# A change to a kernel

A Trainium2 kernel in raw Bass. Each change is traced through the code before it is run; then its result is given, and at the end why.

## The inputs

From the reference program:

~~~python
kernel_name = 'mk_adaln_ffn_d2_seqx_r8_970bf7'
~~~

The reference program's inputs, by name, type and shape:

~~~text
x: float32 [2, 512, 128]
cond_1024: float32 [2, 128]
itok_BxS_2_50255: int32 [2, 512]
L0_cond_weight: float32 [128, 128]
L0_ffn_w1: float32 [512, 128]
L0_ffn_conv_w: float32 [512, 1, 3]
L0_ffn_conv_b: float32 [512]
L0_ffn_w2: float32 [128, 512]
L1_cond_time_maa_k: float32 [128]
L1_cond_time_maa_r: float32 [128]
L1_cond_w_recept: float32 [128, 128]
L1_cond_w_key: float32 [16, 128, 256]
L1_cond_w_value: float32 [16, 256, 128]
L1_ffn_gamma_x: float32 [128]
L1_ffn_gamma_slot: float32 [128]
L1_ffn_slot_embeds: float32 [8, 64, 128]
L1_ffn_w1: float32 [128, 512]
L1_ffn_w2: float32 [512, 128]
~~~

## The kernel

This version passes the check below. Parts that the changes do not touch are left out, as marked.

~~~python
import concourse.bass as bass
from concourse import mybir
from contextlib import ExitStack
def adaln_ffn_depth2_kernel(
    nc: bass.Bass,
    x: bass.AP,
    cond: bass.AP,
    token_ids: bass.AP,
    l0_cond_w: bass.AP,
    l0_w1: bass.AP,
    l0_conv_w: bass.AP,
    l0_conv_b: bass.AP,
    l0_w2: bass.AP,
    maa_k: bass.AP,
    maa_r: bass.AP,
    w_recept: bass.AP,
    w_key: bass.AP,
    w_value: bass.AP,
    gamma_x: bass.AP,
    gamma_slot: bass.AP,
    slot_embeds: bass.AP,
    l1_w1: bass.AP,
    l1_w2: bass.AP,
    out: bass.AP,
):
# ... lines 26 to 29 left out
    ALU = mybir.AluOpType
    ACT = mybir.ActivationFunctionType
    X = mybir.AxisListType.X
    P = 128
    B, S, D = x.shape
    H = l0_w1.shape[0]
    E, _, F = w_key.shape
    NS = slot_embeds.shape[0] * slot_embeds.shape[1]
    F1 = l1_w1.shape[1]
    N = B * S
    C = max(4, N // E)
    T = N // P
    TB = S // P
    HC = H // P
    FC = F // P
    JS = NS // P
    KF = F1 // P
    EPT = P // C
    J = N // P
    HALF = S
    NH = N // HALF
    PAIRS = T // 2
    NCH = B * HC
    QUAD = HALF // (FC * C)
    NQ = E // QUAD
    NL = B * (JS + TB)
    assert D == P and S == 512 and N == E * C and EPT == 2 and JS == 4 and TB == 4 and B == 2 and HC == 4
    MAGIC = 12582912.0
    NOWHERE = 4096.0
    IN_SCALE = float(D) ** -0.5
    HASH = 5099 % E
    ctx = ExitStack()
    with ctx:
        def sb(name, shape, dt=fp32):
            return ctx.enter_context(nc.sbuf_tensor(name, shape, dt))
        def sem(name):
            return ctx.enter_context(nc.semaphore(name))
# ... lines 67 to 94 left out
        magic = sb("magic", [P, 2])
# ... lines 96 to 102 left out
        x1 = sb("x1", [P, T, D])
        xqf = sb("xqf", [P, T, D])
        xqh = sb("xqh", [P, B, S], fp32r)
        xql = sb("xql", [P, B, S], fp32r)
        stat = sb("stat", [P, 12, T])
# ... lines 108 to 110 left out
        wq1T = sb("wq1T", [P, H], fp32r)
# ... lines 112 to 125 left out
        NP = 4
# ... lines 127 to 150 left out
        seTl = sb("seTl", [P, NS], fp32r)
        rowsum = sb("rowsum", [P, 3, NL])
        PR = NQ * QUAD * FC * C // S
        prob = hsq[:, :, :, :, :].rearrange("p q a c n -> p (q a c n)").rearrange("p (r n) -> p r n", r=PR)
# ... lines 155 to 161 left out
        ps = ctx.enter_context(nc.psum_tensor("ps", [P, 8 * 512], fp32))
        def one_hot(t):
            return perm[:, t, :] if t < NP else permT[:, t, :]
        def bank(k):
            return ps[:, 512 * k:512 * k + 512]
# ... lines 167 to 181 left out
        v_in = sem("v_in")
        const_ready = sem("const_ready")
        mod_ops = sem("mod_ops")
        dsum_ready = sem("dsum_ready")
# ... lines 186 to 190 left out
        drms_ready = sem("drms_ready")
        dcol_ready = sem("dcol_ready")
        dvec_ready = sem("dvec_ready")
        xT0_ready = sem("xT0_ready")
        xTs_ready = sem("xTs_ready")
        modl_ready = sem("modl_ready")
        x1_ready = sem("x1_ready")
        w1abs_ready = sem("w1abs_ready")
        w2abs_ready = sem("w2abs_ready")
        wsum_ready = sem("wsum_ready")
        beta_ready = sem("beta_ready")
        w1t_ready = sem("w1t_ready")
        w2t_ready = sem("w2t_ready")
        w1T_ready = sem("w1T_ready")
        w2T_ready = sem("w2T_ready")
        wq1_ready = sem("wq1_ready")
        wq2_ready = sem("wq2_ready")
        xstat = sem("xstat")
        cwb_ready = sem("cwb_ready")
        table_in = sem("table_in")
        xround = sem("xround")
        xq_ready = sem("xq_ready")
        xqT_ready = sem("xqT_ready")
        xqh_ready = sem("xqh_ready")
        xql_ready = sem("xql_ready")
        h_ready = sem("h_ready")
        centre_ready = sem("centre_ready")
        taps_done = sem("taps_done")
        g_ready = sem("g_ready")
        gT_ready = sem("gT_ready")
        hstat = sem("hstat")
        hround_ready = sem("hround_ready")
        hqT_ready = sem("hqT_ready")
        hq_ready = sem("hq_ready")
        o_ready = sem("o_ready")
        xn_ready = sem("xn_ready")
        xnT_ready = sem("xnT_ready")
        xT_ready = sem("xT_ready")
        edge_ready = sem("edge_ready")
        dx_ready = sem("dx_ready")
        xk_ready = sem("xk_ready")
        xr_ready = sem("xr_ready")
        xkT_ready = sem("xkT_ready")
# ... lines 234 to 276 left out
        logit_ready = sem("logit_ready")
        max_ready = sem("max_ready")
# ... lines 279 to 295 left out
        NCONST = 12
        GROUPS = [(t, 2) for t in range(0, T - 2, 2)] + [(T - 2, 1), (T - 1, 1)]
        GROUP_OF = [n for n, (_, count) in enumerate(GROUPS) for _ in range(count)]
        def group_ending(t):
            return GROUP_OF[t] if 0 <= t < T and sum(GROUPS[GROUP_OF[t]]) == t + 1 else None
        def columns_of(n):
            first, count = GROUPS[n]
            return first // TB, slice(P * (first % TB), P * (first % TB + count))
        def in_ring(first, count):
            return slice(P * (first % 4), P * (first % 4 + count))
        STEPS = T + 7
        def h_bank(k):
            return bank((2, 3, 0, 1)[k % 4])
        TURNS = []
# ... lines 310 to 320 left out
        EMPTIED = {"G": hround_ready, "Q": hq_ready, "O": xn_ready, "N": xT_ready, "K": xkl_ready,
                   "S": seT_ready, "W": wrTs_ready}
        FOUR = TURNS.index(("G", 4))
        RING = [4 + n % 4 if n < FOUR else (2, 3, 4, 5, 6, 7)[(n - FOUR) % 6] for n in range(len(TURNS))]
        TURNS += [("S", 0), ("W", 0)]
        RING += [2, 3]
        def tail_bank(kind, n):
            return bank(RING[TURNS.index((kind, n))])
        def wait_tail_bank(pe, kind, n):
            at = TURNS.index((kind, n))
            earlier = [m for m in range(at) if RING[m] == RING[at]]
            if earlier:
                before, m = TURNS[earlier[-1]]
                pe.wait_ge(EMPTIED[before], m + 1)
            else:
                pe.wait_ge(*{4: (xql_ready, B), 5: (wq1_ready, 1), 6: (wq2_ready, 1), 7: (slotrow_ready, NH),
                             2: (taps_done, 2 * NCH), 3: (taps_done, 2 * NCH)}[RING[at]])
        def mix_bank(t):
            return bank((4, 5, 7)[t % 3])[:, 0:D]
        def is_dispatch(u):
            return u % (JS + TB) < JS
        def n_dispatch(u):
            return JS * (u // (JS + TB)) + min(u % (JS + TB) + 1, JS)
        def n_combine(u):
            return u + 1 - n_dispatch(u)
        LAG = 3
# ... lines 347 to 374 left out
        def _(pool):
            pool.memset(ones[:, :], 1.0).then_inc(const_ready, 1)
            pool.memset(ident[:, :], 0.0).then_inc(const_ready, 1)
            pool.memset(upper[:, :], 1.0).then_inc(const_ready, 1)
            pool.wait_ge(const_ready, 3)
            pool.affine_select(out=ident[:, :], in_=ident[:, :], compare_op=ALU.not_equal, fill=1.0,
                               base=0, pattern=[[-1, P]], channel_multiplier=1).then_inc(const_ready, 1)
            pool.affine_select(out=upper[:, :], in_=upper[:, :], compare_op=ALU.is_ge, fill=0.0,
                               base=0, pattern=[[1, P]], channel_multiplier=-1).then_inc(const_ready, 1)
            pool.memset(onesb[:, :], 1.0).then_inc(const_ready, 1)
            pool.iota(iota_e[:, :], pattern=[[1, E]], base=0, channel_multiplier=0,
                      allow_small_or_imprecise_dtypes=True).then_inc(const_ready, 1)
            pool.memset(magic[:, 0:1], MAGIC).then_inc(const_ready, 1)
            pool.memset(magic[:, 1:2], -MAGIC).then_inc(const_ready, 1)
            pool.memset(neghalf[:, :], -0.5).then_inc(const_ready, 1)
            pool.iota(slot_id[:, :], pattern=[[P, J]], base=0, channel_multiplier=1,
                      allow_small_or_imprecise_dtypes=True).then_inc(const_ready, 1)
            pool.iota(iota_s[:, :], pattern=[[1, N]], base=0, channel_multiplier=0,
                      allow_small_or_imprecise_dtypes=True).then_inc(const_ready, 1)
            pool.wait_ge(dcol_ready, 1)
            pool.wait_ge(const_ready, 10)
            pool.tensor_tensor(dcol[:, 1, :], dcol[:, 0, :], neghalf[:, 0:B], ALU.pow).then_inc(drms_ready, 1)
            pool.tensor_copy(onesr[:, :], ones[:, :]).then_inc(onesr_ready, 1)
            pool.wait_ge(slot_ready, 1)
            pool.wait_ge(const_ready, NCONST)
            pool.tensor_tensor(diag[:, :, :], ident[:, :].unsqueeze(1).to_broadcast([P, T, P]),
                               route[:, 3, :].unsqueeze(2).to_broadcast([P, T, P]), ALU.mult).then_inc(diag_ready, 1)
            for t in range(T):
                pool.tensor_scalar(one_hot(t), iota_s[:, :], route[:, 3, t:t + 1], None, ALU.is_equal)\
                    .then_inc(perm_ready, 1)
            pool.wait_ge(sestat, 2)
            pool.tensor_tensor(rowsum[:, 2, 0:JS], stat[:, 10, 0:JS], neghalf[:, 0:JS], ALU.pow).then_inc(serms, 1)
            pool.wait_ge(slotrow_ready, NH)
            for j in range(J):
                if j >= NP:
                    pool.wait_ge(disp_added, j + 1)
                pool.tensor_scalar(permT[:, j, :], slotrow[:, :], slot_id[:, j:j + 1], None, ALU.is_equal)\
                    .then_inc(permT_ready, 1)
            for b in range(B):
                pool.wait_ge(zclip_ready, b + 1)
                for t in range(TB * b, TB * b + TB, 2):
                    pool.tensor_tensor(stat[:, 9, t:t + 2], stat[:, 8, t:t + 2], neghalf[:, 0:2], ALU.pow)\
                        .then_inc(zrms_ready, 1)
        @block.scalar
        def _(act):
            act.dma_start(crows[:, :], cond).then_inc(cond_in, 16)
            act.dma_start(w0[:, :], l0_cond_w).then_inc(w0_in, 16)
            act.dma_start(ids[:, :], token_ids.rearrange("b (t p) -> (b t) p", p=P)).then_inc(ids_in, 16)
            act.wait_ge(const_ready, 1)
            act.activation(spare[:, 0:1], ones[:, 0:1], ACT.Silu).then_inc(table_in, 1)
            act.wait_ge(xT0_ready, 1)
            act.wait_ge(mod_ops, 2)
            act.activation(xTs[:, 0, :], bank(0), ACT.Copy, scale=ys[:, 0, 0:1]).then_inc(xTs_ready, 1)
            act.wait_ge(drow_ready, 1)
            act.activation(dvec[:, :, :].rearrange("p b d -> p (b d)"), bank(2)[:, 0:B * D], ACT.Copy)\
                .then_inc(dvec_ready, 1)
            act.wait_ge(w2_in, 16)
            act.activation(w2t[:, :], w2_sb[:, :], ACT.Abs, accum_out=beta[:, 1:2]).then_inc(w2abs_ready, 1)
            act.wait_ge(const_ready, 9)
            act.wait_ge(beta_ready, 2)
            act.activation(w1t[:, :, :].rearrange("p c d -> p (c d)"), w1_sb[:, :, :].rearrange("p c d -> p (c d)"),
                           ACT.Identity, bias=magic[:, 0:1], scale=beta[:, 6:7]).then_inc(w1t_ready, 1)
            def take_xq_hi(b):
                act.wait_ge(xqT_ready, b + 1)
                act.activation(xqh[:, b, :], bank((0, 4)[b]), ACT.Copy).then_inc(xqh_ready, 1)
            take_xq_hi(0)
            def round_w2():
                act.wait_ge(beta_ready, 4)
                act.activation(w2t[:, :], w2_sb[:, :], ACT.Identity, bias=magic[:, 0:1], scale=beta[:, 7:8])\
                    .then_inc(w2t_ready, 1)
            def take_w2():
                act.wait_ge(w2T_ready, 1)
                act.activation(wq2T[:, :, :], bank(6).rearrange("p (c d) -> p c d", c=HC), ACT.Identity,
                               bias=magic[:, 1:2]).then_inc(wq2_ready, 1)
            def slot_rows(half):
                act.wait_ge(row_ready, half + 1)
                act.activation(slotrow[:, HALF * half:HALF * half + HALF], bank(7), ACT.Copy)\
                    .then_inc(slotrow_ready, 1)
            def centre_tap(k):
                c = k % HC
                act.wait_ge(h_ready, k + 1)
                if k == 0:
                    act.wait_ge(vcols_ready, 1)
                    act.wait_ge(cwb_ready, 1)
                if k >= 4:
                    act.wait_ge(g_ready, k - 3)
                act.activation(conv4[k % 4], h_bank(k), ACT.Identity, bias=cb[:, c:c + 1],
                               scale=cwb[:, c, 1:2]).then_inc(centre_ready, 1)
            def silu(k):
                act.wait_ge(taps_done, 2 * (k + 1))
                act.activation(g[:, k // HC, k % HC, :], conv4[k % 4], ACT.Silu).then_inc(g_ready, 1)
            def round_hidden(t):
                act.wait_ge(gT_ready, t + 1)
                act.wait_ge(hstat, 4 * t + 3)
                if t >= 2:
                    act.wait_ge(hqT_ready, t - 1)
                act.activation(hr2[:, t % 2, :], tail_bank("G", t), ACT.Identity, bias=magic[:, 0:1],
                               scale=stat[:, 5, t:t + 1]).then_inc(hround_ready, 1)
            def take_hidden(t):
                act.wait_ge(hqT_ready, t + 1)
                if t >= 2:
                    act.wait_ge(o_ready, t - 1)
                act.activation(hq[:, t % 2, :, :], tail_bank("Q", t).rearrange("p (c n) -> p c n", c=HC),
                               ACT.Identity, bias=magic[:, 1:2]).then_inc(hq_ready, 1)
            def take_xT(n):
                b, c = columns_of(n)
                act.wait_ge(xnT_ready, n + 1)
                act.activation(xT[:, b, 1 + c.start:1 + c.stop], tail_bank("N", n)[:, 0:c.stop - c.start], ACT.Copy)\
                    .then_inc(xT_ready, 1)
            def take_xk_hi(n):
                w, own = P * GROUPS[n][1], in_ring(*GROUPS[n])
                act.wait_ge(xkT_ready, n + 1)
                if sum(GROUPS[n]) > 4:
                    act.wait_ge(disp_added, sum(GROUPS[n]) - 4)
                act.activation(xkh[:, own], tail_bank("K", n)[:, 0:w], ACT.Copy).then_inc(xkh_ready, 1)
# ... lines 490 to 505 left out
            for s in range(STEPS):
                k = HC + 1 + s
                if k + 1 < NCH:
                    centre_tap(k + 1)
                if group_ending(s - 5) is not None:
                    take_xk_hi(group_ending(s - 5))
                if 0 <= s - 1 < T:
                    take_hidden(s - 1)
                if s < T:
                    round_hidden(s)
                if group_ending(s - 3) is not None:
                    take_xT(group_ending(s - 3))
                if k < NCH:
# ... lines 519 to 522 left out
            act.wait_ge(gam_ready, 2)
            act.activation(seT[:, :], tail_bank("S", 0), ACT.Copy, scale=beta[:, 3:4]).then_inc(seT_ready, 1)
            act.wait_ge(wrT_ready, 1)
            act.activation(wrT[:, :], tail_bank("W", 0)[:, 0:D], ACT.Copy).then_inc(wrTs_ready, 1)
# ... lines 527 to 538 left out
            def z_squares(b):
                act.wait_ge(z_ready, b + 1)
                act.activation(zsq[:, b, :], zraw[:, S * b:S * b + S], ACT.Square).then_inc(zsq_ready, 1)
            def take_zn_hi(b):
                act.wait_ge(znT_ready, b + 1)
                act.activation(zTh[:, b, :], bank((3, 7)[b]), ACT.Copy).then_inc(zTh_ready, 1)
            z_squares(0)
            take_zn_hi(0)
            z_squares(1)
            def exponent(u):
                act.wait_ge(max_ready, u + 1)
                if u >= PR:
                    act.wait_ge(probT_ready, u - PR + 1)
                act.activation(prob[:, u % PR, :], bank(u % 4), ACT.Exp, bias=rowsum[:, 0, u:u + 1],
                               accum_out=rowsum[:, 1, u:u + 1]).then_inc(exp_ready, 1)
            def take_dispP(u):
                b, j = u // (JS + TB), u % (JS + TB)
                act.wait_ge(probT_ready, u + 1)
                act.activation(dispP[:, b, :, P * j:P * j + P], bank(4 + u % 2).rearrange("p (i n) -> p i n", i=TB),
                               ACT.Copy).then_inc(dispP_ready, 1)
            def take_combP(u):
                b, i = u // (JS + TB), u % (JS + TB) - JS
                act.wait_ge(probT_ready, u + 1)
                act.activation(combP[:, b, :, P * i:P * i + P], bank(5).rearrange("p (j n) -> p j n", j=JS),
                               ACT.Copy).then_inc(combP_ready[1], 1)
            for u in range(NL + LAG):
                if u == 6:
                    take_zn_hi(1)
                if u < NL:
                    exponent(u)
                if u >= LAG and is_dispatch(u - LAG):
                    take_dispP(u - LAG)
                elif u >= LAG and (u - LAG) % 2:
                    take_combP(u - LAG)
            for b in range(B):
                for k in range(KF):
                    n = KF * b + k
                    act.wait_ge(up_ready, n + 1)
                    act.activation(hT[:, b, k, :], bank(n % 4), ACT.Gelu).then_inc(hT_ready, 1)
            for b in range(B):
                act.wait_ge(down_ready, b + 1)
                act.activation(proc[:, b, :, :], bank((6, 0)[b]).rearrange("p (j d) -> p j d", j=JS), ACT.Copy)\
                    .then_inc(proc_ready, 1)
        @block.vector
        def _(dve):
            dve.wait_ge(condT_ready, 1)
            dve.tensor_copy(condT[:, :], bank(6)[:, 0:B]).then_inc(mod_ops, 1)
            dve.wait_ge(mod_ops, 1)
            dve.tensor_scalar(ys[:, 0, :], condT[:, :], IN_SCALE, None, ALU.mult).then_inc(mod_ops, 1)
            dve.wait_ge(mod_ops, 2)
            dve.tensor_tensor(ys[:, 1, :], ys[:, 0, :], ys[:, 0, :], ALU.mult).then_inc(mod_ops, 1)
            dve.wait_ge(w0_in, 16)
            dve.tensor_tensor(w0sq[:, :], w0[:, :], w0[:, :], ALU.mult).then_inc(mod_ops, 1)
            dve.wait_ge(ids_in, 16)
            dve.tensor_scalar(idi[:, 0, :], ids[:, :], E - 1, None, ALU.bitwise_and).then_inc(id_ops, 1)
            dve.wait_ge(id_ops, 1)
            dve.tensor_scalar(idi[:, 1, :], idi[:, 0, :], float(HASH), None, ALU.mult).then_inc(id_ops, 1)
            dve.wait_ge(dsum_ready, 1)
            dve.tensor_scalar(dcol[:, 0, :], bank(5)[:, 0:B], 1e-8, None, ALU.add).then_inc(dcol_ready, 1)
            dve.wait_ge(id_ops, 2)
            dve.tensor_scalar(idi[:, 2, :], idi[:, 1, :], E - 1, None, ALU.bitwise_and).then_inc(id_ops, 1)
            dve.wait_ge(xT0_ready, 2)
            dve.tensor_scalar(xTs[:, 1, :], bank(1), ys[:, 0, 1:2], None, ALU.mult).then_inc(mod_ops, 1)
            dve.wait_ge(id_ops, 3)
            dve.tensor_copy(idf[:, :], idi[:, 2, :]).then_inc(id_ops, 1)
            dve.wait_ge(const_ready, 7)
            dve.wait_ge(drms_ready, 1)
            for b in range(B):
                dve.tensor_scalar(ddiag[:, b, :], ident[:, :], dcol[:, 1, b:b + 1], None, ALU.mult)\
                    .then_inc(ddiag_ready, 1)
            dve.wait_ge(w1_in, 16)
            dve.tensor_reduce(beta[:, 0:1], w1_sb[:, :, :].rearrange("p c d -> p (c d)"), X, ALU.add,
                              apply_absolute_value=True).then_inc(w1abs_ready, 1)
            dve.wait_ge(ecolT_ready, 1)
            dve.tensor_copy(ecol[:, :], bank(7)[:, 0:T]).then_inc(ecol_ready, 1)
# ... lines 614 to 617 left out
            def demodulate(b):
                c = slice(TB * b, TB * b + TB)
                dve.wait_ge(modl_ready, b + 1)
                dve.wait_ge(dvec_ready, 1)
                dve.tensor_tensor(x1[:, c, :], bank(3 + b).rearrange("p (t d) -> p t d", t=TB),
                                  dvec[:, b, :].unsqueeze(1).to_broadcast([P, TB, D]), ALU.mult)\
                    .then_inc(x1_ready, 1)
            def largest(b):
                c = slice(TB * b, TB * b + TB)
                dve.wait_ge(x1_ready, b + 1)
                dve.tensor_reduce(stat[:, 0, c], x1[:, c, :], X, ALU.max, apply_absolute_value=True)\
                    .then_inc(xstat, 1)
            def scale_of(b, part):
                c = slice(TB * b, TB * b + TB)
                if part == 0:
                    dve.wait_ge(xstat, 3 * b + 1)
                    dve.tensor_scalar(stat[:, 1, c], stat[:, 0, c], 1e-5, 1.0 / 127.0, ALU.max, ALU.mult)\
                        .then_inc(xstat, 1)
                else:
                    dve.wait_ge(xstat, 3 * b + 2)
                    dve.reciprocal(stat[:, 2, c], stat[:, 1, c]).then_inc(xstat, 1)
            def round_x(b):
                dve.wait_ge(xstat, 3 * b + 3)
                for t in range(TB * b, TB * b + TB):
                    dve.tensor_scalar(xqf[:, t, :], x1[:, t, :], stat[:, 2, t:t + 1], MAGIC, ALU.mult, ALU.add)\
                        .then_inc(xround, 1)
            def rescale(b):
                for t in range(TB * b, TB * b + TB):
                    dve.wait_ge(xround, t + 1)
                    dve.tensor_scalar(xqf[:, t, :], xqf[:, t, :], MAGIC, stat[:, 1, t:t + 1],
                                      ALU.subtract, ALU.mult).then_inc(xq_ready, 1)
            def take_xq_lo(b):
                dve.wait_ge(xqh_ready, b + 1)
                dve.tensor_tensor(xql[:, b, :], bank((0, 4)[b]), xqh[:, b, :], ALU.subtract).then_inc(xql_ready, 1)
            def weight_scale(n):
                dve.wait_ge(wsum_ready, n + 1)
                dve.tensor_scalar(beta[:, 4 + n:5 + n], bank(6)[:, 0:1], 1.0 / (H * D), 1e-5, ALU.mult, ALU.max)\
                    .then_inc(beta_ready, 1)
                dve.wait_ge(beta_ready, 2 * n + 1)
                dve.reciprocal(beta[:, 6 + n:7 + n], beta[:, 4 + n:5 + n]).then_inc(beta_ready, 1)
            demodulate(0)
            largest(0)
            weight_scale(0)
            scale_of(0, 0)
            scale_of(0, 1)
            round_x(0)
            rescale(0)
            dve.wait_ge(w1t_ready, 1)
            w1tf = w1t[:, :, :].rearrange("p c d -> p (c d)")
            dve.tensor_scalar(w1tf, w1tf, MAGIC + 1.0, MAGIC - 1.0, ALU.min, ALU.max).then_inc(w1t_ready, 1)
            dve.wait_ge(vecT_ready, 1)
            dve.tensor_copy(vcols[:, :], bank(2)[:, 2 * P:2 * P + HC + 4]).then_inc(vcols_ready, 1)
            demodulate(1)
            dve.wait_ge(w1T_ready, 1)
            dve.tensor_scalar(wq1T[:, :], bank(5), MAGIC, None, ALU.subtract).then_inc(wq1_ready, 1)
            take_xq_lo(0)
            dve.wait_ge(count_ready, 1)
            dve.tensor_tensor(picked[:, :, :], bank(7)[:, P:2 * P].rearrange("p (t e) -> p t e", t=T),
                              onehot[:, :, :], ALU.mult).then_inc(route_ops, 1)
            dve.wait_ge(conv_in, 16)
            dve.tensor_scalar(cwb[:, :, :], cw[:, :, :], beta[:, 4:5], None, ALU.mult).then_inc(cwb_ready, 1)
            dve.wait_ge(route_ops, 1)
            dve.tensor_reduce(route[:, 0, :], picked[:, :, :], X, ALU.add).then_inc(route_ops, 1)
            largest(1)
            scale_of(1, 0)
            dve.wait_ge(route_ops, 2)
            dve.tensor_scalar(route[:, 1, :], route[:, 0, :], float(C), NOWHERE, ALU.is_gt, ALU.mult)\
                .then_inc(route_ops, 1)
            scale_of(1, 1)
            dve.scalar_tensor_tensor(route[:, 2, :], ecol[:, :], float(C), route[:, 0, :], ALU.mult, ALU.add)\
                .then_inc(route_ops, 1)
            weight_scale(1)
            dve.wait_ge(route_ops, 4)
            dve.scalar_tensor_tensor(route[:, 3, :], route[:, 1, :], -1.0, route[:, 2, :], ALU.add, ALU.add)\
                .then_inc(slot_ready, 1)
            def slot_norms():
                dve.wait_ge(se_in, 16)
                dve.wait_ge(w1T_ready, 1)
                for j in range(JS):
                    sq = dve.scalar_tensor_tensor(sen[:, j, :], se[:, j, :], 1.0, se[:, j, :], ALU.mult, ALU.mult,
                                                  accum_out=stat[:, 11, j:j + 1])
                sq.then_inc(sestat, 1)
                dve.wait_ge(sestat, 1)
                dve.tensor_scalar(stat[:, 10, 0:JS], stat[:, 11, 0:JS], 1e-24, None, ALU.max).then_inc(sestat, 1)
            def columns():
                dve.wait_ge(vcols_ready, 1)
                dve.tensor_copy(xT[:, :, 0:1], condT[:, :].unsqueeze(2)).then_inc(edge_ready, 1)
                dve.tensor_scalar(beta[:, 2:3], gx[:, :], float(D) ** 0.5, None, ALU.mult).then_inc(gam_ready, 1)
                dve.tensor_scalar(beta[:, 3:4], gs[:, :], gx[:, :], float(D), ALU.mult, ALU.mult).then_inc(gam_ready, 1)
            def outer_tap(k, first):
                c, h, cv = k % HC, h_bank(k), conv4[k % 4]
                if first:
                    dve.wait_ge(centre_ready, k + 1)
                    dve.scalar_tensor_tensor(cv[:, 1:S], h[:, 0:S - 1], cwb[:, c, 0:1], cv[:, 1:S],
                                             ALU.mult, ALU.add).then_inc(taps_done, 1)
                else:
                    dve.wait_ge(taps_done, 2 * k + 1)
                    dve.scalar_tensor_tensor(cv[:, 0:S - 1], h[:, 1:S], cwb[:, c, 2:3], cv[:, 0:S - 1],
                                             ALU.mult, ALU.add).then_inc(taps_done, 1)
            def hidden_scale(t, part):
                if part == 0:
                    dve.wait_ge(gT_ready, t + 1)
                    dve.tensor_reduce(stat[:, 4, t:t + 1], tail_bank("G", t), X, ALU.max,
                                      apply_absolute_value=True).then_inc(hstat, 1)
                elif part == 1:
                    dve.wait_ge(hstat, 4 * t + 1)
                    dve.tensor_scalar(stat[:, 7, t:t + 1], stat[:, 4, t:t + 1], 1e-5, 1.0 / 127.0,
                                      ALU.max, ALU.mult).then_inc(hstat, 1)
                else:
                    dve.wait_ge(hstat, 4 * t + 2)
                    dve.reciprocal(stat[:, 5, t:t + 1], stat[:, 7, t:t + 1]).then_inc(hstat, 1)
                    dve.tensor_scalar(stat[:, 6, t:t + 1], stat[:, 7, t:t + 1], beta[:, 5:6], None, ALU.mult)\
                        .then_inc(hstat, 1)
            def residual(t):
                dve.wait_ge(o_ready, t + 1)
                dve.wait_ge(hstat, 4 * t + 4)
                dve.scalar_tensor_tensor(xn[:, t, :], tail_bank("O", t)[:, 0:D], stat[:, 6, t:t + 1], x_sb[:, t, :],
                                         ALU.mult, ALU.add).then_inc(xn_ready, 1)
            def token_shift(n):
                b, c = columns_of(n)
                cur = xT[:, b, 1 + c.start:1 + c.stop]
                dve.wait_ge(xT_ready, n + 1)
                if n == 0:
                    dve.wait_ge(edge_ready, 1)
                dve.tensor_tensor(dx[:, b, c], xT[:, b, c], cur, ALU.subtract).then_inc(dx_ready, 1)
                dve.wait_ge(dx_ready, n + 1)
                if sum(GROUPS[n]) > 4:
                    dve.wait_ge(xkT_ready, GROUP_OF[sum(GROUPS[n]) - 5] + 1)
                dve.scalar_tensor_tensor(xk[:, in_ring(*GROUPS[n])], dx[:, b, c], mk[:, :], cur, ALU.mult, ALU.add)\
                    .then_inc(xk_ready, 1)
            def gate_input(b):
                dve.scalar_tensor_tensor(xr[:, b, :], dx[:, b, :], mr[:, :], xT[:, b, 1:S + 1], ALU.mult, ALU.add)\
                    .then_inc(xr_ready, 1)
            def take_xk_lo(n):
                dve.wait_ge(xkh_ready, n + 1)
                w, own = P * GROUPS[n][1], in_ring(*GROUPS[n])
                dve.tensor_tensor(xkl[:, own], tail_bank("K", n)[:, 0:w], xkh[:, own], ALU.subtract)\
                    .then_inc(xkl_ready, 1)
            def outer_taps(k):
                outer_tap(k, True)
                outer_tap(k, False)
# ... lines 759 to 765 left out
            dve.wait_ge(w2t_ready, 1)
            dve.tensor_scalar(w2t[:, :], w2t[:, :], MAGIC + 1.0, MAGIC - 1.0, ALU.min, ALU.max).then_inc(w2t_ready, 1)
            columns()
            outer_taps(4)
            for s in range(STEPS):
# ... lines 771 to 785 left out
                if s == T + 3:
                    dve.wait_ge(serms, 1)
                    for j in range(JS):
                        dve.tensor_scalar(sen[:, j, :], se[:, j, :], rowsum[:, 2, j:j + 1], None, ALU.mult)\
                            .then_inc(sen_ready, 1)
            dve.wait_ge(disp_added, T)
# ... lines 792 to 800 left out
            dve.wait_ge(seT_halves, 1)
            dve.tensor_tensor(seTl[:, :], seT[:, :], seTh[:, :], ALU.subtract).then_inc(seT_halves, 1)
            for hf in range(NH):
                dve.wait_ge(eoh_ready, hf + 1)
                hs = slice(HALF * hf, HALF * hf + HALF)
                dve.tensor_tensor(eol[:, hs], bank(2 + hf), eoh[:, hs], ALU.subtract).then_inc(eol_ready, 1)
            dve.wait_ge(v_in, 32)
            dve.tensor_copy(v1h, v1[:, :]).then_inc(v1_halves, 1)
            dve.wait_ge(v1_halves, 1)
            dve.tensor_tensor(v1l, v1[:, :], v1h, ALU.subtract).then_inc(v1_halves, 1)
            def gated(b):
                dve.wait_ge(y_ready, b + 1)
                dve.wait_ge(gate_ready, b + 1)
                dve.tensor_tensor(zraw[:, S * b:S * b + S], bank(4 + b), gate[:, b, :], ALU.mult).then_inc(z_ready, 1)
            def clip_norm(b):
                dve.wait_ge(zsum_ready, b + 1)
                dve.tensor_scalar(stat[:, 8, TB * b:TB * b + TB], bank(4 + b)[:, 0:TB], 1e-24, None, ALU.max)\
                    .then_inc(zclip_ready, 1)
            def normalise(b):
                dve.wait_ge(zT_ready, b + 1)
                for t in range(TB * b, TB * b + TB):
                    dve.wait_ge(zrms_ready, t // 2 + 1)
                    dve.tensor_scalar(zn[:, t, :], bank(6 + b)[:, P * (t % TB):P * (t % TB) + P],
                                      stat[:, 9, t:t + 1], None, ALU.mult).then_inc(zn_ready, 1)
            def take_zn_lo(b):
                dve.wait_ge(zTh_ready, b + 1)
                dve.tensor_tensor(zTl[:, b, :], bank((3, 7)[b]), zTh[:, b, :], ALU.subtract).then_inc(zTl_ready, 1)
            gated(0)
            clip_norm(0)
            normalise(0)
            take_zn_lo(0)
            gated(1)
            def take_slots(b):
                dve.wait_ge(slots_ready, b + 1)
                dve.tensor_scalar(slotsTh[:, b, :], bank(6 + b), beta[:, 2:3], None, ALU.mult)\
                    .then_inc(slotsTh_ready, 1)
                dve.wait_ge(slotsTh_ready, b + 1)
                dve.scalar_tensor_tensor(slotsTl[:, b, :], bank(6 + b), beta[:, 2:3], slotsTh[:, b, :],
                                         ALU.mult, ALU.subtract).then_inc(slotsTl_ready, 1)
            for u in range(NL + LAG):
                if u == 3:
                    clip_norm(1)
                if u == 5:
                    normalise(1)
                if u == 7:
                    take_zn_lo(1)
                if u < NL:
                    dve.wait_ge(logit_ready, u + 1)
                    dve.tensor_reduce(rowsum[:, 0, u:u + 1], bank(u % 4), X, ALU.max, negate=True)\
                        .then_inc(max_ready, 1)
                if 2 <= u < NL + 2:
                    v = u - 2
                    dve.wait_ge(exp_ready, v + 1)
                    dve.reciprocal(rowsum[:, 2, v:v + 1], rowsum[:, 1, v:v + 1]).then_inc(den_ready, 1)
                    if is_dispatch(v):
                        dve.wait_ge(den_ready, v + 1)
                        dve.tensor_scalar(prob[:, v % PR, :], prob[:, v % PR, :], rowsum[:, 2, v:v + 1], None,
                                          ALU.mult).then_inc(prob_ready, 1)
                v = u - LAG
                if v >= 0 and not is_dispatch(v) and v % 2 == 0:
                    b, i = v // (JS + TB), v % (JS + TB) - JS
                    dve.wait_ge(probT_ready, v + 1)
                    dve.tensor_copy(combP[:, b, :, P * i:P * i + P],
                                    bank(4).rearrange("p (j n) -> p j n", j=JS)).then_inc(combP_ready[0], 1)
                if u == 14:
                    take_slots(0)
            take_slots(1)
            for b in range(B):
                for i in range(TB):
                    t = TB * b + i
                    u = (JS + TB) * b + JS + i
                    dve.wait_ge(mix_ready, t + 1)
                    dve.wait_ge(den_ready, u + 1)
                    dve.scalar_tensor_tensor(res[:, t, :], mix_bank(t), rowsum[:, 2, u:u + 1],
                                             xn[:, t, :], ALU.mult, ALU.add).then_inc(res_ready, 1)
        @block.tensor
        def _(pe):
            mm = nc.tensor.matmul
            turn = nc.tensor.transpose
            pe.wait_ge(const_ready, 6)
            pe.wait_ge(cond_in, 16)
            turn(bank(6)[:, 0:B], crows[:, :], ident[0:B, 0:B]).then_inc(condT_ready, 1)
            for b in range(B):
                pe.wait_ge(x_in[b], 16)
                for i in range(TB):
                    last = turn(bank(b)[:, P * i:P * i + P], x_sb[:, TB * b + i, :], ident[:, :])
                last.then_inc(xT0_ready, 1)
            pe.wait_ge(mod_ops, 4)
            mm(bank(5)[:, 0:B], w0sq[:, :], ys[:, 1, :], start=True, stop=True).then_inc(dsum_ready, 1)
            def modulated(b):
                if b == 0:
                    pe.wait_ge(xTs_ready, 1)
                else:
                    pe.wait_ge(mod_ops, 5)
                for i in range(TB):
                    last = mm(bank(3 + b)[:, D * i:D * i + D], xTs[:, b, P * i:P * i + P], w0[:, :],
                              start=True, stop=True)
                last.then_inc(modl_ready, 1)
            modulated(0)
# ... lines 900 to 902 left out
            mm(bank(2)[:, 0:B * D], ones[:, :], ddiag[:, :, :].rearrange("p b n -> p (b n)"),
               start=True, stop=True).then_inc(drow_ready, 1)
            def weight_sum(n):
                pe.wait_ge((w1abs_ready, w2abs_ready)[n], 1)
                if n:
                    pe.wait_ge(beta_ready, n)
                mm(bank(6)[:, 0:1], ones[:, :], beta[:, n:n + 1], start=True, stop=True).then_inc(wsum_ready, 1)
            weight_sum(0)
            modulated(1)
            pe.wait_ge(onehot_ready, 1)
            cnt = bank(7)[:, P:2 * P]
            oh = onehot[:, :, :].rearrange("p t e -> p (t e)")
            mm(cnt, upper[:, :], oh, start=True, stop=False)
            for k in range(1, T):
                last = mm(cnt[:, E * k:T * E], onesb[:, :], oh[:, 0:(T - k) * E], start=False, stop=(k == T - 1))
            last.then_inc(count_ready, 1)
            def turn_xq(b):
                pe.wait_ge(xq_ready, TB * (b + 1))
                for i in range(TB):
                    last = turn(bank((0, 4)[b])[:, P * i:P * i + P], xqf[:, TB * b + i, :], ident[:, :])
                last.then_inc(xqT_ready, 1)
            pe.wait_ge(vec_in, 16 * 5)
# ... lines 925 to 928 left out
            for c in range(HC):
                last = turn(bank(5)[:, P * c:P * c + P], w1t[:, c, :], ident[:, :])
            last.then_inc(w1T_ready, 1)
            weight_sum(1)
            def turn_w2():
                pe.wait_ge(w2t_ready, 2)
                for c in range(HC):
                    last = turn(bank(6)[:, P * c:P * c + P], w2t[:, P * c:P * c + P], ident[:, :])
                last.then_inc(w2T_ready, 1)
            def slot_rows(half):
                pe.wait_ge(onesr_ready, 1)
                pe.wait_ge(diag_ready, 1)
                if half:
                    pe.wait_ge(slotrow_ready, half)
                mm(bank(7), onesr[:, :], diag[:, TB * half:TB * half + TB, :].rearrange("p t n -> p (t n)"),
                   start=True, stop=True).then_inc(row_ready, 1)
            def hidden(k):
                b, c = k // HC, k % HC
                if k == 0:
                    pe.wait_ge(wq1_ready, 1)
                    pe.wait_ge(vcols_ready, 1)
                    pe.wait_ge(x1_ready, 1)
                pe.wait_ge(xql_ready, b + 1)
                if k >= 4:
                    pe.wait_ge(taps_done, 2 * (k - 3))
                mm(h_bank(k), wq1T[:, P * c:P * c + P], xqh[:, b, :], start=True, stop=False)
                mm(h_bank(k), wq1T[:, P * c:P * c + P], xql[:, b, :], start=False, stop=True)\
                    .then_inc(h_ready, 1)
            def turn_g(t):
                b, i = t // TB, t % TB
                pe.wait_ge(g_ready, HC * (b + 1))
                wait_tail_bank(pe, "G", t)
                for c in range(HC):
                    last = turn(tail_bank("G", t)[:, P * c:P * c + P], g[:, b, c, P * i:P * i + P], ident[:, :])
                last.then_inc(gT_ready, 1)
            def turn_hq(t):
                pe.wait_ge(hround_ready, t + 1)
                wait_tail_bank(pe, "Q", t)
                for c in range(HC):
                    last = turn(tail_bank("Q", t)[:, P * c:P * c + P], hr2[:, t % 2, P * c:P * c + P],
                                ident[:, :])
                last.then_inc(hqT_ready, 1)
            def down0(t):
                pe.wait_ge(hq_ready, t + 1)
                if t == 0:
                    pe.wait_ge(wq2_ready, 1)
                wait_tail_bank(pe, "O", t)
                for c in range(HC):
                    last = mm(tail_bank("O", t)[:, 0:D], hq[:, t % 2, c, :], wq2T[:, c, :], start=(c == 0), stop=(c == HC - 1))
                last.then_inc(o_ready, 1)
            def turn_xn(n):
                first, count = GROUPS[n]
                pe.wait_ge(xn_ready, first + count)
                wait_tail_bank(pe, "N", n)
                for i in range(count):
                    last = turn(tail_bank("N", n)[:, P * i:P * (1 + i)], xn[:, first + i, :], ident[:, :])
                last.then_inc(xnT_ready, 1)
            def turn_xk(n):
                pe.wait_ge(xk_ready, n + 1)
                wait_tail_bank(pe, "K", n)
                first, count = GROUPS[n]
                for i in range(count):
                    last = turn(tail_bank("K", n)[:, P * i:P * i + P], xk[:, in_ring(first + i, 1)], ident[:, :])
                last.then_inc(xkT_ready, 1)
            def dispatch(t):
                own = in_ring(t, 1)
                pe.wait_ge(perm_ready, t + 1)
                pe.wait_ge(xkl_ready, GROUP_OF[t] + 1)
                for half in range(NH):
                    pm = one_hot(t)[:, HALF * half:HALF * half + HALF]
                    mm(bank(half), xkh[:, own], pm, start=(t == 0), stop=False)
                for half in range(NH):
                    pm = one_hot(t)[:, HALF * half:HALF * half + HALF]
                    last = mm(bank(half), xkl[:, own], pm, start=False, stop=(t == T - 1))
                last.then_inc(disp_added, 1)
# ... lines 1004 to 1055 left out
            for b in range(B):
                mm(bank(b), wrT[:, :], xr[:, b, :], start=True, stop=True).then_inc(rlog_ready, 1)
            pe.wait_ge(val_in, 16)
            pe.wait_ge(seT_ready, 1)
# ... lines 1060 to 1071 left out
            def turn_zraw(b):
                pe.wait_ge(z_ready, b + 1)
                for i in range(TB):
                    o = S * b + P * i
                    last = turn(bank(6 + b)[:, P * i:P * i + P], zraw[:, o:o + P], ident[:, :])
                last.then_inc(zT_ready, 1)
            def turn_z(b):
                for i in range(TB):
                    pe.wait_ge(zn_ready, TB * b + i + 1 if b == 0 else TB * (b + 1))
                    last = turn(bank((3, 7)[b])[:, P * i:P * i + P], zn[:, TB * b + i, :], ident[:, :])
                last.then_inc(znT_ready, 1)
            def z_sums(b):
                pe.wait_ge(zsq_ready, b + 1)
                for i in range(TB):
                    last = mm(bank(4 + b)[:, i:i + 1], zsq[:, b, P * i:P * i + P], ones[:, 0:1], start=True, stop=True)
                last.then_inc(zsum_ready, 1)
# ... lines 1088 to 1099 left out
            def logits(u):
# ... lines 1101 to 1112 left out
                if is_dispatch(u):
                    mm(bank(u % 4), wl, mh, start=False, stop=False)
                    pe.wait_ge(zTl_ready, b + 1)
                    mm(bank(u % 4), wh, ml, start=False, stop=True).then_inc(logit_ready, 1)
                else:
                    mm(bank(u % 4), wh, ml, start=False, stop=False)
                    mm(bank(u % 4), wl, mh, start=False, stop=True).then_inc(logit_ready, 1)
            def turn_prob(u):
                pe.wait_ge(exp_ready, u + 1)
                if is_dispatch(u):
                    pe.wait_ge(prob_ready, n_dispatch(u))
                if u >= 2:
                    if is_dispatch(u - 2):
                        pe.wait_ge(dispP_ready, n_dispatch(u - 2))
                    else:
                        pe.wait_ge(combP_ready[u % 2], n_combine(u - 2) // 2 + (1 - u % 2) * (n_combine(u - 2) % 2))
                for i in range(4):
                    last = turn(bank(4 + u % 2)[:, P * i:P * i + P], prob[:, u % PR, P * i:P * i + P], ident[:, :])
                last.then_inc(probT_ready, 1)
            def slots(b, i):
                if i == 0:
                    pe.wait_ge(dispP_ready, JS * (b + 1))
                    pe.wait_ge(zn_ready if b == 0 else zTl_ready, (T, B)[b])
                last = mm(bank(6 + b), zn[:, TB * b + i, :], dispP[:, b, i, :], start=(i == 0), stop=(i == TB - 1))
                if i == TB - 1:
                    last.then_inc(slots_ready, 1)
            def up1(b):
                pe.wait_ge(slotsTl_ready, b + 1)
                pe.wait_ge(v1_halves, 2)
                for k in range(KF):
                    n = KF * b + k
                    if n >= 4:
                        pe.wait_ge(hT_ready, n - 3)
                    c = slice(P * k, P * k + P)
                    mm(bank(n % 4), v1h[:, c], slotsTh[:, b, :], start=True, stop=False)
                    mm(bank(n % 4), v1h[:, c], slotsTl[:, b, :], start=False, stop=False)
                    mm(bank(n % 4), v1l[:, c], slotsTh[:, b, :], start=False, stop=True).then_inc(up_ready, 1)
            def down1(b):
                pe.wait_ge(hT_ready, KF * (b + 1))
                for j in range(JS):
                    for k in range(KF):
                        last = mm(bank((6, 0)[b])[:, D * j:D * j + D], hT[:, b, k, P * j:P * j + P], v2[:, k, :],
                                  start=(k == 0), stop=(k == KF - 1))
                last.then_inc(down_ready, 1)
            def combine(b):
                pe.wait_ge(proc_ready, b + 1)
                for taken in combP_ready:
                    pe.wait_ge(taken, TB // 2 * (b + 1))
                for i in range(TB):
                    t = TB * b + i
                    if t >= 3:
                        pe.wait_ge(res_ready, t - 2)
                    for j in range(JS):
                        last = mm(mix_bank(t), combP[:, b, j, P * i:P * i + P], proc[:, b, j, :],
                                  start=(j == 0), stop=(j == JS - 1))
                    last.then_inc(mix_ready, 1)
            pe.wait_ge(v_in, 32)
            for u in range(NL + LAG):
                if u < NL:
                    logits(u)
                if u == 2:
                    turn_zraw(1)
                    z_sums(1)
                if u >= LAG:
                    turn_prob(u - LAG)
                if u == 5:
                    turn_z(1)
                if 9 <= u < 9 + TB:
                    slots(0, u - 9)
                if u >= NL + LAG - TB:
                    slots(1, u - (NL + LAG - TB))
            up1(0)
            up1(1)
            down1(0)
            down1(1)
            combine(0)
            combine(1)
_INS = ['x', 'cond_1024', 'itok_BxS_2_50255', 'L0_cond_weight', 'L0_ffn_w1', 'L0_ffn_conv_w', 'L0_ffn_conv_b',
        'L0_ffn_w2', 'L1_cond_time_maa_k', 'L1_cond_time_maa_r', 'L1_cond_w_recept', 'L1_cond_w_key',
        'L1_cond_w_value', 'L1_ffn_gamma_x', 'L1_ffn_gamma_slot', 'L1_ffn_slot_embeds', 'L1_ffn_w1', 'L1_ffn_w2']
_OUTS = [((2, 512, 128), 'float32')]
def kernel(**inputs):
    import numpy as _np
    import concourse.bacc as _bacc
    from concourse import mybir as _mybir
    from concourse.bass_utils import run_bass_kernel_spmd as _run
    nc = _bacc.Bacc("TRN2", target_bir_lowering=False, num_devices=1)
    arrays, args = {}, []
    for name in _INS:
        a = _np.ascontiguousarray(inputs[name])
        arrays[f"in_{name}_dram"] = a
        args.append(nc.dram_tensor(f"in_{name}_dram", a.shape, _mybir.dt.from_np(a.dtype), kind="ExternalInput").ap())
    for i, (shape, dtype) in enumerate(_OUTS):
        dt = _mybir.dt.from_np(_np.dtype(dtype))
        args.append(nc.dram_tensor(f"out_{i}_dram", shape, dt, kind="ExternalOutput").ap())
# ... lines 1208 to 1212 left out
~~~

## The check

Each version is built for the chip and then run in the instruction-level simulator with its race detector on. The run must end, and the outputs must be finite and agree with the reference within bounds. A version can fail by a data race, a semaphore race, a deadlock, NaN or inf, wrong values, a read of memory that it has not written, or a refusal by the build. The simulator fills memory that was never written with NaN and refuses most reads of bytes that still belong to an earlier tile.

## Change 1, to the kernel above

~~~diff
--- before.py
+++ after.py
@@ -209,6 +209,7 @@
         cwb_ready = sem("cwb_ready")
         table_in = sem("table_in")
         xround = sem("xround")
+        xround_act = sem("xround_act")
         xq_ready = sem("xq_ready")
         xqT_ready = sem("xqT_ready")
         xqh_ready = sem("xqh_ready")
@@ -431,6 +432,11 @@
             act.wait_ge(w2_in, 16)
             act.activation(w2t[:, :], w2_sb[:, :], ACT.Abs, accum_out=beta[:, 1:2]).then_inc(w2abs_ready, 1)
             act.wait_ge(const_ready, 9)
+            act.wait_ge(xstat, 3)
+            for t in (2, 3):
+                act.activation(xqf[:, t, :], x1[:, t, :], ACT.Identity, bias=magic[:, 0:1],
+                               scale=stat[:, 2, t:t + 1]).then_inc(xround_act, 1)
+            act.wait_ge(const_ready, 9)
             act.wait_ge(beta_ready, 2)
             act.activation(w1t[:, :, :].rearrange("p c d -> p (c d)"), w1_sb[:, :, :].rearrange("p c d -> p (c d)"),
                            ACT.Identity, bias=magic[:, 0:1], scale=beta[:, 6:7]).then_inc(w1t_ready, 1)
@@ -438,6 +444,8 @@
                 act.wait_ge(xqT_ready, b + 1)
                 act.activation(xqh[:, b, :], bank((0, 4)[b]), ACT.Copy).then_inc(xqh_ready, 1)
             take_xq_hi(0)
+            act.wait_ge(w1T_ready, 1)
+            act.activation(wq1T[:, :], bank(5), ACT.Identity, bias=magic[:, 1:2]).then_inc(wq1_ready, 1)
             def round_w2():
                 act.wait_ge(beta_ready, 4)
                 act.activation(w2t[:, :], w2_sb[:, :], ACT.Identity, bias=magic[:, 0:1], scale=beta[:, 7:8])\
@@ -562,14 +570,14 @@
                 act.activation(combP[:, b, :, P * i:P * i + P], bank(5).rearrange("p (j n) -> p j n", j=JS),
                                ACT.Copy).then_inc(combP_ready[1], 1)
             for u in range(NL + LAG):
-                if u == 6:
+                if u == 7:
                     take_zn_hi(1)
-                if u < NL:
-                    exponent(u)
                 if u >= LAG and is_dispatch(u - LAG):
                     take_dispP(u - LAG)
                 elif u >= LAG and (u - LAG) % 2:
                     take_combP(u - LAG)
+                if u < NL:
+                    exponent(u)
             for b in range(B):
                 for k in range(KF):
                     n = KF * b + k
@@ -639,11 +647,16 @@
             def round_x(b):
                 dve.wait_ge(xstat, 3 * b + 3)
                 for t in range(TB * b, TB * b + TB):
+                    if t in (2, 3):
+                        continue
                     dve.tensor_scalar(xqf[:, t, :], x1[:, t, :], stat[:, 2, t:t + 1], MAGIC, ALU.mult, ALU.add)\
                         .then_inc(xround, 1)
             def rescale(b):
                 for t in range(TB * b, TB * b + TB):
-                    dve.wait_ge(xround, t + 1)
+                    if t in (2, 3):
+                        dve.wait_ge(xround_act, t - 1)
+                    else:
+                        dve.wait_ge(xround, t + 1 if t < 2 else t - 1)
                     dve.tensor_scalar(xqf[:, t, :], xqf[:, t, :], MAGIC, stat[:, 1, t:t + 1],
                                       ALU.subtract, ALU.mult).then_inc(xq_ready, 1)
             def take_xq_lo(b):
@@ -668,8 +681,6 @@
             dve.wait_ge(vecT_ready, 1)
             dve.tensor_copy(vcols[:, :], bank(2)[:, 2 * P:2 * P + HC + 4]).then_inc(vcols_ready, 1)
             demodulate(1)
-            dve.wait_ge(w1T_ready, 1)
-            dve.tensor_scalar(wq1T[:, :], bank(5), MAGIC, None, ALU.subtract).then_inc(wq1_ready, 1)
             take_xq_lo(0)
             dve.wait_ge(count_ready, 1)
             dve.tensor_tensor(picked[:, :, :], bank(7)[:, P:2 * P].rearrange("p (t e) -> p t e", t=T),
@@ -840,9 +851,9 @@
             for u in range(NL + LAG):
                 if u == 3:
                     clip_norm(1)
-                if u == 5:
+                if u == 4:
                     normalise(1)
-                if u == 7:
+                if u == 6:
                     take_zn_lo(1)
                 if u < NL:
                     dve.wait_ge(logit_ready, u + 1)
~~~

### Trace

1. The hunks in diff order.
 - a: new semaphore `xround_act`.
 - b: ACT waits `xstat` 3, then writes `xqf` tiles 2 and 3 from `x1`, `stat[:, 2]` and `magic[:, 0:1]`. The `const_ready` 9 wait is repeated.
 - c: ACT waits `w1T_ready` 1, reads bank 5, writes `wq1T` and increments `wq1_ready`.
 - d: ACT softmax loop. `take_zn_hi(1)` moves from u == 6 to u == 7, and `exponent(u)` moves behind the take of u - LAG.
 - e: DVE `round_x` skips t = 2 and 3, and the `rescale` waits are renumbered.
 - f: the DVE read of bank 5 into `wq1T` is removed, with its `w1T_ready` wait.
 - g: DVE softmax loop. `normalise(1)` moves from u == 5 to u == 4, and `take_zn_lo(1)` from u == 7 to u == 6.

2. Hunk b, inputs. Are `x1` tiles 2 and 3 and their scale written when ACT reads them? `largest(0)` takes `xstat` to 1 after waiting on `x1_ready` 1. `scale_of(0, 0)` takes it to 2, and the reciprocal into `stat[:, 2, 0:4]` takes it to 3. The next increment comes from `largest(1)`, later on DVE. A wait for 3 therefore covers the scale and, through it, `x1[:, 0:4, :]`. `magic` column 0 is the eighth Pool increment of `const_ready`, inside the wait for 9. The later DVE writes to `stat` for batch 1 use columns 4 to 7, so they are disjoint.

3. Hunks b and e, counts. `xround` now gets 2 increments in batch 0 and 4 in batch 1. `rescale` waits: t=0 for 1, t=1 for 2, t=4 for 3, t=5 for 4, t=7 for 6. For t=2 and t=3 it waits `xround_act` 1 and 2, the two ACT increments. Each wait matches its writer. The ACT operands are SBUF fp32 with [P, 1] pointer operands. The Trainium skill (ScalarE page) gives `func(scale * in + bias)` as one fused multiply-add, so only rare ties can round differently from the DVE pair. The same form already rounds `w1t` and `hr2`.

4. Hunk b, progress. Can ACT's wait for `xstat` 3 close a cycle? DVE needs `modl_ready` 1, `dvec_ready` 1 (an earlier ACT instruction) and `wsum_ready` 1 from `weight_sum(0)`, which waits on `w1abs_ready`, a DVE reduction earlier in its stream. None of these comes from ACT after the new wait. DVE then waits `w1t_ready` 1 only after `rescale(0)`, whose ACT inputs precede the `w1t` activation. No cycle appears in the printed lines.

5. Hunks c and f. `wq1T` is written by ACT after `w1T_ready` 1, whose increment sits on the last transpose into bank 5. `magic[:, 1:2]` is the ninth `const_ready` increment and has been waited for. Both users are covered: `hidden(0)` waits `wq1_ready` 1 before reading `wq1T`, and `wait_tail_bank` uses the same semaphore for the first reuse of bank 5. DVE loses its early `w1T_ready` wait, but `slot_norms` keeps one of its own. Could ACT stall here? On PE the `w1T` transposes come before `weight_sum(1)`, and DVE reaches the `w1t` clamp without needing `wq1T`. The lines around 925 are left out, but the later ACT step `round_w2` already needed `beta_ready` 4, which DVE formerly produced after waiting on `w1T_ready`. The order is possible.

6. Hunk d, the reorder alone. At u = 3 ACT runs `take_dispP(0)`, needing `probT_ready` 1, before `exponent(3)`. PE runs `turn_prob(0)` in its u = 3, after `logits(3)`, and needs `exp_ready` 1 and `prob_ready` 1. DVE gives `prob_ready` 1 in its u = 2. Nothing there needs `exponent(3)`. At u = 10, `take_dispP(7)` would be wrong because unit 7 is a combine unit; `(u - LAG) % 2` is 1, so `take_combP(7)` runs after `probT_ready` 8, which needs `exp_ready` 8 from ACT's u = 7. At the last trip, u = 18, only `take_combP(15)` remains. The waits within `logits` are partly left out.

7. Hunk g, `normalise(1)` at u == 4. It needs `zT_ready` 2 from PE's u == 2, and `zrms_ready` through `clip_norm(1)` in DVE's u == 3, fed by `z_sums(1)` in PE's u == 2. Both lie behind. Bank 7 is next written by `turn_z(1)`, which waits `zn_ready` 8. This move holds.

8. Hunks d and g together: who lets `take_zn_lo(1)` go at DVE u == 6? Its first line is `dve.wait_ge(zTh_ready, b + 1)`, so it waits for 2. `take_zn_hi(0)` before the loop gives 1. The second increment is `take_zn_hi(1)`, now at the head of ACT's u == 7.

9. What must ACT finish before that point? Its trip u = 6 runs `take_dispP(3)` and then `exponent(6)`. The latter begins with `act.wait_ge(max_ready, u + 1)`, a wait for 7. `max_ready` is incremented once per DVE trip by the `tensor_reduce` into `rowsum[:, 0, u:u + 1]`. The trips u = 0 to 5 give 6, and the seventh comes from trip u = 6.

10. Order within DVE's trip 6: `if u == 6: take_zn_lo(1)` stands above `if u < NL:` with the reduction. The DVE stream is in order, so the seventh increment cannot be issued until `zTh_ready` is 2. ACT cannot reach the activation that makes it 2 until `max_ready` is 7. DVE holds at `zTh_ready` = 1 and ACT at `max_ready` = 6. Before the change, ACT ran `take_zn_hi(1)` at its u == 6 ahead of `exponent(6)`, and DVE waited at u == 7 with `max_ready` already 7. The two moves in opposite directions close a cycle.

11. Could another increment break it? The printed increments of `zTh_ready` are only in `take_zn_hi`, and those of `max_ready` only in the DVE reduction. PE can run `turn_z(1)` at u == 5, but that only raises `znT_ready`, which is not the missing count.

12. Weighing: the rounding split and the `wq1T` move close in counts and order, and no race precedes the softmax. The ACT and DVE cycle at trip 6 does not depend on timing and is met on every schedule. The forecast is a deadlock.

Verdict before the run: it deadlocks (chance of passing: 2 in 100).

### Result

The version deadlocked.

~~~text
DeadlockException: Deadlock detected!
simulate(): machine quiescent with 17 timeline(s) still parked — deadlock:
  core 0 I-1449: parked on SemWait { wait: SyncWait { sync_type: semaphore, id: 121, ant_name: Some("zTh_ready"), wait_mode: sem_ge_imm, wait_value: Some(2), wait_reg: None }, receive_overhead_ns: 12 }
  core 0 I-1704: parked on SemWait { wait: SyncWait { sync_type: semaphore, id: 96, ant_name: Some("barrier_Pool_Activation_PE_DVE_SP_gather"), wait_mode: sem_ge_imm, wait_value: Some(4), wait_reg: None }, receive_overhead_ns: 8 }
  core 0 I-334: parked on SemWait { wait: SyncWait { sync_type: semaphore, id: 213, ant_name: Some("max_ready"), wait_mode: sem_ge_imm, wait_value: Some(7), wait_reg: None }, receive_overhead_ns: 4 }
  core 0 I-70: parked on SemWait { wait: SyncWait { sync_type: semaphore, id: 230, ant_name: Some("res_ready"), wait_mode: sem_ge_imm, wait_value: Some(2), wait_reg: None }, receive_overhead_ns: 0 }
  core 0 I-750: parked on SemWait { wait: SyncWait { sync_type: semaphore, id: 121, ant_name: Some("zTh_ready"), wait_mode: sem_ge_imm, wait_value: Some(2), wait_reg: None }, receive_overhead_ns: 7 }
[cut]
~~~

## Trying a fix

Step 10 found this: the message's DVE wait for `zTh_ready` 2 and ACT wait for `max_ready` 7 are its two. The repair must put `take_zn_hi(1)` before `exponent(6)`; returning it to u == 6 keeps both DVE moves and the ACT reorder.

~~~diff
--- before.py
+++ after.py
@@ -571,5 +571,5 @@
                                ACT.Copy).then_inc(combP_ready[1], 1)
             for u in range(NL + LAG):
-                if u == 7:
+                if u == 6:
                     take_zn_hi(1)
                 if u >= LAG and is_dispatch(u - LAG):
~~~

ACT now reaches `take_zn_hi(1)` after `exponent(5)`, which needs `max_ready` 6 from DVE trip 5. Its `znT_ready` 2 comes from PE trip 5, fed by `normalise(1)` in DVE trip 4. DVE trip 6 can therefore proceed, and `zTl_ready` 2 precedes the batch 1 logits. The remaining risk is a race through the moved `wq1T` write, whose neighbouring buffers and left-out waits in `logits` are only partly visible. Chance of passing: 88 in 100.

The patched version passed the check.

The pass confirms that moving the line back removes the cycle, and it settles the forecast's race doubt for the simulator; the patched version was not run on a chip. The patch cures the fault and gives up only ACT's later `take_zn_hi(1)`. "The repair must put `take_zn_hi(1)` before `exponent(6)`" is too strong: by the code, `take_zn_lo(1)` back at u == 7 would do too (not run). No hunk is proven alone.

## Why change 1 failed

Each engine's stream is in order, and a `wait_ge` holds everything behind it, so an increment placed behind a wait cannot help to release that wait. The rule comes from the code. Before the change, the hand-over stood one trip earlier on ACT than on DVE, so no wait ahead of it on ACT needed an increment behind DVE's wait. The gap itself is not required: the patched version has both at the head of trip 6 and passes.

A chip would hang too, since no timing satisfies both waits. The Trainium skill's page on debugging hangs lists an unsatisfiable set of semaphore waits as a cause (not run on a chip).

The trace in hindsight. The forecast was right, and steps 8 to 10 decided it.

Step 5 leaned on left-out lines for the order of `round_w2`, and step 6 on partly left-out `logits`. Step 3's remark that only rare ties round differently was an estimate. Since the failing run reached the softmax loop, the doubts about progress in steps 4 and 5 are settled for the simulator. The patched version leaves the rounding split and the `wq1T` move in place, and its pass settles their values within the check's bounds. The same pass shows that the take of u - LAG can stand ahead of `exponent(u)`, and `normalise(1)` at u == 4, as steps 6 and 7 held. The trace named no second fault, and the pass shows none.

To carry over. When a hand-over between two in-order engine streams is shifted later on the producer, earlier on the consumer, or both, list every wait the producer meets before its place and check that none needs, directly or through another engine, an increment that stands behind the consumer's wait.
